# A change to a kernel

A Trainium2 kernel in raw Bass. Each change is traced through the code before it is run; then its result is given, and at the end why.

## The inputs

From the reference program:

~~~python
kernel_name = 'mk_seq_preln_d1_jaxref_r4_a13de0'
~~~

The reference program's inputs, by name, type and shape:

~~~text
L0_attn_x: float32 [32, 512, 256]
L0_attn_W_charge: float32 [1, 256]
L0_attn_b_charge: float32 [1]
L0_attn_W_shell: float32 [64, 256]
L0_attn_b_shell: float32 [64]
L0_attn_omega: float32 [32, 64]
L0_attn_rff_bias: float32 [32]
L0_attn_W_combine: float32 [64, 320]
L0_attn_W_v: float32 [256, 256]
L0_attn_b_v: float32 [256]
L0_attn_W_out: float32 [256, 256]
L0_attn_b_out: float32 [256]
L0_attn_log_temp: float32 []
L0_ffn_slot_init: float32 [64, 256]
L0_ffn_slot_scale: float32 [64, 1]
L0_ffn_w1: float32 [128, 512]
L0_ffn_b1: float32 [128]
L0_ffn_w2: float32 [64, 128]
L0_ffn_b2: float32 [64]
L0_ffn_gru_wih: float32 [768, 256]
L0_ffn_gru_whh: float32 [768, 256]
L0_ffn_gru_bih: float32 [768]
L0_ffn_gru_bhh: float32 [768]
L0_ffn_wv: float32 [256, 256]
L0_ffn_bv: float32 [256]
L0_ffn_wo: float32 [256, 256]
L0_ffn_bo: float32 [256]
L0_ffn_tau: float32 [1]
~~~

## The kernel

This version passes the check below. Parts that the changes do not touch are left out, as marked.

~~~python
import numpy as np
import concourse.bass as bass
from concourse import mybir
from contextlib import ExitStack
B, N, D = 32, 512, 256
S, H, R, C = 64, 128, 32, 64
ORDER = 4
FP = mybir.dt.float32
BF = mybir.dt.bfloat16
ALU = mybir.AluOpType
ACT = mybir.ActivationFunctionType
AX = mybir.AxisListType
MAGIC = 12582912.0
TWO_PI = 6.283185307179586
PI_HI = 6.28125
PI_LO = TWO_PI - PI_HI
PI_CLAMP = 3.1415925
FEATS = 353
class Queues:
    def __init__(self, nc, ctx):
        self.nc, self.ctx = nc, ctx
        self.lists = {k: [] for k in ("pe", "act", "dve", "pool", "sp")}
        self.sems, self.counts, self.at, self.seen = {}, {}, {}, {}
    def sem(self, name):
        if name not in self.sems:
            self.sems[name] = self.ctx.enter_context(self.nc.semaphore("s_" + name))
            self.counts[name] = 0
        return self.sems[name]
    def need(self, eng, *products):
        for name, n in products:
            if n < 0:
                continue
            sem, value = self.at[(name, n)]
            if self.seen.get((eng, sem), 0) >= value:
                continue
            self.seen[(eng, sem)] = value
            s = self.sems[sem]
            self.lists[eng].append(lambda e, s=s, v=value: e.wait_ge(s, v))
    def put(self, eng, fn, name=None, n=0, sem=None, by=1):
        if name is None:
            self.lists[eng].append(fn)
            return
        sem = sem or name
        s = self.sem(sem)
        self.counts[sem] += by
        self.at[(name, n)] = (sem, self.counts[sem])
        self.lists[eng].append(lambda e: fn(e).then_inc(s, by))
class Banks:
    def __init__(self, q, tensors):
        self.q, self.tensors, self.n = q, tensors, 0
        self.freed = [None] * len(tensors)
    def take(self):
        i = self.n % len(self.tensors)
        self.n += 1
        if self.n > len(self.tensors):
            assert self.freed[i] is not None, "taken again before its reader is queued"
            self.q.need("pe", self.freed[i])
        self.freed[i] = None
        return i, self.tensors[i]
def build(nc, a, out):
    ctx = ExitStack()
    with ctx:
        q = Queues(nc, ctx)
        need, put = q.need, q.put
        def sb(name, shape, dt=FP):
            return ctx.enter_context(nc.sbuf_tensor(name, shape, dt))
        banks = [ctx.enter_context(nc.psum_tensor(f"ps{i}", [128, 512], FP)) for i in range(8)]
        T = Banks(q, banks[0:2])
        L = Banks(q, banks[2:4])
        G = Banks(q, banks[4:7])
        O = Banks(q, banks[7:8])
        ident = sb("ident", [128, 128])
        identb = sb("identb", [128, 128], BF)
        maskb = sb("maskb", [128, 128], BF)
        ones = sb("ones", [128, 128])
        W1 = sb("W1", [128, 2, FEATS])
        biasM = sb("biasM", [128, FEATS])
        biasC = sb("biasC", [128, 2, R])
        wc = sb("wc", [128, 3, C])
        wcs = sb("wcs", [128, 3])
        U = sb("U", [128, N])
        Wk = sb("Wk", [128, N])
        w1a = sb("w1a", [128, 2, H])
        b1 = sb("b1", [128, 1])
# ... lines 85 to 87 left out
        GH = sb("GH", [128, 6, S])
        HN = sb("HN", [128, 2, S])
        bihn = sb("bihn", [128, 6])
        S0 = sb("S0", [128, 2, S])
        Wvo = sb("Wvo", [128, 2, D])
        bSV = sb("bSV", [128, D])
        half = sb("half", [128, 8])
        scr = sb("scr", [128, 64])
        NX = 6
        X = sb("X", [128, NX, 4, D])
        stats = sb("stats", [128, 2, 4, 6])
        mv = sb("mv", [128, 2, 4, 2])
        rs = sb("rs", [128, 2, 3, 4])
        xn = sb("xn", [128, 2, 4, D])
        xnT = sb("xnT", [128, 2, 2, N])
        VS = sb("VS", [128, 4, 4, FEATS])
        tg = sb("tg", [128, 2, 4, 2 * R])
        tg2 = sb("tg2", [128, 2, 4, 2 * R])
        qq = sb("qq", [128, 2, 4, 4])
        n2 = sb("n2", [128, 2, 2, 4])
        tp = sb("tp", [128, 2, 4, 5, 64])
        tpT = sb("tpT", [128, 2, 3, N])
        QT = sb("QT", [128, 2, N])
        KT = sb("KT", [128, 2, N])
        nmax = sb("nmax", [128, 8])
        rsum = sb("rsum", [128, 8])
        rinv = sb("rinv", [128, 8])
        E = sb("E", [128, 3, N])
        ET = sb("ET", [128, 2, N])
        NY = 6
        x1 = sb("x1", [128, NY, 4, D])
        stats2 = sb("stats2", [128, 2, 4, 6])
        mv2 = sb("mv2", [128, 2, 4, 2])
        rs2 = sb("rs2", [128, 2, 3, 4])
        xm = sb("xm", [128, 4, 4, D])
        xmT = sb("xmT", [128, 2, 2, N])
        hT = sb("hT", [128, 2, N])
        lg = sb("lg", [128, 2, 2, 4, S])
        m8 = sb("m8", [128, 2, 4, 8])
        asum = sb("asum", [128, 2, 2, 4])
        AL = sb("AL", [128, 2, 4, 2, S])
        alt = sb("alt", [128, 2, S])
        rw = sb("rw", [128, S])
        GI = sb("GI", [128, 2, 2, 2, S])
        grz = sb("grz", [128, 4, 2, S])
        gn = sb("gn", [128, 2, 2, S])
        gt = sb("gt", [128, 2, 2, S])
        SN = sb("SN", [128, 2, 2, S])
        SV = sb("SV", [128, 2, D])
        aT = sb("aT", [128, 2, N])
        wv_n = x1[:, 0, 0:2, :]
        woT = x1[:, 0, 2:4, :]
        fwv = x1[:, 1, 0:2, :]
        fwoT = x1[:, 1, 2:4, :]
        whh = x1[:, 2:4, :, :].rearrange("p a t d -> p (a t d)")[:, 0:2 * 3 * D].rearrange("p (c n) -> p c n", c=2)
        stg = x1[:, 4, :, :].rearrange("p t d -> p (t d)")
        bvc = stg[:, 0:2]
        boutr = stg[0:1, 8:8 + D]
        fbvc = stg[:, 2:4]
        fbor = stg[0:1, 264:264 + D]
        wsh = stg[0:64, 520:776]
        omT = stg[0:64, 776:808]
        bshc = stg[0:64, 808:809]
        brow = stg[0:1, 812:812 + 65]
        rbB = stg[:, 880:912]
        mslot = stg[:, 912:914]
        bhh = stg[:, 914:920]
        ltb = stg[:, 920:921]
        taub = stg[:, 921:922]
        tmp8 = stg[:, 922:938]
        stg2 = x1[:, 5, :, :].rearrange("p t d -> p (t d)")
        w1b = stg2[:, 0:2 * H].rearrange("p (c n) -> p c n", c=2)
        sscale = stg2[:, 256:320]
        bcA = stg2[:, 320:320 + 256].rearrange("p (c n) -> p c n", c=2)
        bcB = stg2[:, 576:576 + 256].rearrange("p (c n) -> p c n", c=2)
        bcS = stg2[0:64, 832:960]
        b2raw = stg2[:, 960:1024]
        def load(dst, src, eng="sp"):
            put(eng, lambda e, d=dst, s=src: e.dma_start(d, s), "w" if eng == "sp" else "wf", 0, by=16)
        def loadf(dst, src):
            load(dst, src, "act")
        def chunks(ap, c=2):
            return ap.rearrange("(c p) n -> p c n", c=c)
        def load_x(b):
            need("sp", ("x1", b - NX))
            put("sp", lambda e, b=b: e.dma_start(X[:, b % NX, :, :], a["x"][b].rearrange("(t p) d -> p t d", p=128)),
                "x", b, sem=f"x{b % NX}", by=16)
        load_x(0)
        load_x(1)
        load(wv_n, chunks(a["W_v"]))
        load(woT, chunks(a["W_outT"]))
        load(wsh, a["W_shell"])
        load(omT, a["omegaT"])
        load(bshc, a["b_shell"].rearrange("(p a) -> p a", a=1))
        load(brow[:, 0:64], a["b_shell"].rearrange("(a n) -> a n", a=1))
        load(brow[:, 64:65], a["b_charge"].rearrange("(a n) -> a n", a=1))
        load(W1[:, :, 256:321], chunks(a["W_scT"]))
        load(bvc, a["b_v"])
        load(boutr, a["b_out"].rearrange("(a n) -> a n", a=1))
# ... lines 187 to 210 left out
        chain = [0]
        def pool(fn, last=None):
            if chain[0]:
                need("pool", ("cp", chain[0] - 1))
            put("pool", fn, "cp", chain[0])
            chain[0] += 1
# ... lines 217 to 226 left out
        pool(lambda e: e.memset(half[:, :], -0.5))
        def stat(src, t, src_p, b, st, m, tag):
            d = b % 2
            need("dve", src_p, (tag + "_n", b - 2))
            put("dve", lambda e: e.bn_stats(st[:, d, t, :], src[:, t, :]), tag + "_s", 4 * b + t)
            need("dve", (tag + "_s", 4 * b + t))
            put("dve", lambda e: e.bn_aggr(m[:, d, t, :], st[:, d, t, :]), tag + "_a", 4 * b + t)
        def norm(src, src_p, b, m, r, dst, tag, war):
            d = b % 2
            need("pool", (tag + "_a", 4 * b + 3), src_p)
            put("pool", lambda e: e.tensor_scalar(r[:, d, 1, :], m[:, d, :, 1], 1e-5, None, ALU.add), tag + "_v", b)
            need("pool", (tag + "_v", b))
            put("pool", lambda e: e.tensor_tensor(r[:, d, 0, :], r[:, d, 1, :], half[:, 0:4], ALU.pow), tag + "_r", b)
            need("pool", (tag + "_r", b))
            put("pool", lambda e: e.tensor_tensor(r[:, d, 1, :], m[:, d, :, 0], r[:, d, 0, :], ALU.mult),
                tag + "_m", b)
            need("pool", (tag + "_m", b))
            put("pool", lambda e: e.tensor_scalar(r[:, d, 2, :], r[:, d, 1, :], -1.0, None, ALU.mult), tag + "_m2", b)
            need("pool", (tag + "_m2", b), *war)
            for t in range(4):
                put("pool", lambda e, t=t: e.tensor_scalar(dst[:, t, :], src[:, t, :], r[:, d, 0, t:t + 1],
                                                           r[:, d, 2, t:t + 1], ALU.mult, ALU.add),
                    *((tag + "_n", b) if t == 3 else ()))
        def norm1(k):
            for b in (2 * k, 2 * k + 1):
                for t in range(4):
                    stat(X[:, b % NX, :, :], t, ("x", b), b, stats, mv, "ln")
                    if t % 2:
                        yield
                norm(X[:, b % NX, :, :], ("x", b), b, mv, rs, xn[:, b % 2, :, :], "ln", [("xnT", 2 * (b - 2) + 1)])
                yield
        need("pool", ("cp", chain[0] - 1))
        need("dve", ("cp", chain[0] - 1))
        for _ in norm1(0):
# ... lines 261 to 286 left out
        pool(lambda e: e.tensor_copy(bcS, bshc.broadcast_to([64, 128])))
        setup_pool = ("cp", chain[0] - 1)
        dch = [0]
        def dve(fn):
            if dch[0]:
                need("dve", ("cd", dch[0] - 1))
            put("dve", fn, "cd", dch[0])
            dch[0] += 1
        need("dve", setup_pool, ("w", 0))
        dve(lambda e: e.reciprocal(t8(8), t8(4)))
        dve(lambda e: e.tensor_scalar(U[:, :], U[:, :], tmp8[:, 8:9], None, ALU.mult))
        for c in range(2):
            dve(lambda e, c=c: e.tensor_scalar(wc[:, c, :], wc[:, c, :], wcs[:, c:c + 1], None, ALU.mult))
        dve(lambda e: e.tensor_scalar(wc[0:64, 2, :], wc[0:64, 2, :], wcs[0:64, 2:3], None, ALU.mult))
        setup_dve = ("cd", dch[0] - 1)
        dve(lambda e: e.tensor_scalar(tg[:, 0, 0, 0:R], rbB, 1.0 / TWO_PI, MAGIC, ALU.mult, ALU.add))
        dve(lambda e: e.tensor_scalar(tg[:, 0, 0, 0:R], tg[:, 0, 0, 0:R], MAGIC, None, ALU.subtract))
        dve(lambda e: e.scalar_tensor_tensor(tg[:, 0, 1, 0:R], tg[:, 0, 0, 0:R], -PI_HI, rbB, ALU.mult, ALU.add))
        dve(lambda e: e.scalar_tensor_tensor(biasC[:, 1, :], tg[:, 0, 0, 0:R], -PI_LO, tg[:, 0, 1, 0:R],
                                             ALU.mult, ALU.add))
        dve(lambda e: e.tensor_scalar(biasC[:, 0, :], biasC[:, 1, :], TWO_PI / 4, None, ALU.add))
        def setup_mm(w, steps, evac, extra=None):
            i, p = G.take()
            for s, (l, r) in enumerate(steps):
                last = s == len(steps) - 1
                m, n = l.shape[-1], r.shape[-1]
                fn = lambda e, p=p, l=l, r=r, s=s, last=last, m=m, n=n: e.matmul(
                    p[0:m, 0:n], l, r, start=s == 0, stop=last)
                if last:
                    put("pe", fn, "sm", q.counts.get("sm", 0))
                else:
                    put("pe", fn)
            need("dve", ("sm", q.counts["sm"] - 1))
            dve(lambda e, p=p: evac(e, p))
            G.freed[i] = ("cd", dch[0] - 1)
        need("pe", setup_pool, setup_dve, ("w", 0))
        for c in range(2):
            cs = slice(c * 128, c * 128 + 128)
            setup_mm(D, [(wv_n[:, k, cs], woT[:, k, :]) for k in range(2)],
                     lambda e, p, c=c: e.tensor_copy(W1[:, c, 0:256], p[:, 0:256]))
            setup_mm(R, [(wsh[:, cs], omT)], lambda e, p, c=c: e.tensor_copy(W1[:, c, 321:353], p[:, 0:R]))
        setup_mm(D, [(bcA[:, k, :], woT[:, k, :]) for k in range(2)] + [(ones[0:1, :], boutr)],
                 lambda e, p: e.tensor_copy(biasM[:, 0:256], p[:, 0:256]))
        setup_mm(R, [(bcS, omT)], lambda e, p: e.tensor_copy(biasM[:, 321:353], p[:, 0:R]))
        setup_mm(65, [(ones[0:1, :], brow[:, 0:65])], lambda e, p: e.tensor_copy(biasM[:, 256:321], p[:, 0:65]))
        ready = ("cd", dch[0] - 1)
        for eng in ("pe", "act", "pool"):
            need(eng, ready)
        def slot_setup():
            need("pool", ("wf", 0))
            pool(lambda e: e.tensor_scalar(t8(6), taub, -1.0, None, ALU.mult))
            pool(lambda e: e.tensor_tensor(t8(6), taub, t8(6), ALU.subtract))
            pool(lambda e: e.tensor_scalar(t8(7), taub, 0.0, None, ALU.max))
            pool(lambda e: e.tensor_scalar(t8(7), t8(7), 2.0, None, ALU.mult))
            pool(lambda e: e.tensor_tensor(t8(7), t8(7), taub, ALU.subtract))
            pool(lambda e: e.tensor_scalar(t8(7), t8(7), 0.1, None, ALU.add))
            pool(lambda e: e.tensor_tensor(S0[:, :, :], S0[:, :, :],
                                           sscale.unsqueeze(1).broadcast_to([128, 2, S]), ALU.mult))
            pool(lambda e: e.tensor_copy(bcB, fbvc.unsqueeze(2).broadcast_to([128, 2, 128])))
            pool_done = ("cp", chain[0] - 1)
            need("dve", pool_done, ("wf", 0))
            dve(lambda e: e.reciprocal(t8(9), t8(7)))
            dve(lambda e: e.tensor_scalar(w2[:, :], w2[:, :], t8(9), None, ALU.mult))
            dve(lambda e: e.tensor_scalar(b2[:, :], b2raw, t8(9), None, ALU.mult))
            dve(lambda e: e.tensor_reduce(mslot, S0[:, :, :], AX.X, ALU.add))
            dve(lambda e: e.tensor_scalar(mslot, mslot, 1.0 / S, None, ALU.mult))
            dve(lambda e: e.tensor_tensor(bhh[:, 0:4], bhh[:, 0:4], bihn[:, 0:4], ALU.add))
            yield
            need("pe", pool_done, ("cd", dch[0] - 1), ("wf", 0))
            for c in range(2):
                cs = slice(c * 128, c * 128 + 128)
                setup_mm(D, [(fwv[:, k, cs], fwoT[:, k, :]) for k in range(2)],
                         lambda e, p, c=c: e.tensor_copy(Wvo[:, c, :], p[:, 0:256]))
                yield
            setup_mm(D, [(bcB[:, k, :], fwoT[:, k, :]) for k in range(2)] + [(ones[0:1, :], fbor)],
                     lambda e, p: e.tensor_copy(bSV[:, :], p[:, 0:256]))
            yield
            setup_mm(1, [(w1b[:, k, :], mslot[:, k:k + 1]) for k in range(2)],
                     lambda e, p: e.tensor_tensor(b1[:, :], b1[:, :], p[:, 0:1], ALU.add))
            yield
            for j in range(6):
                setup_mm(S, [(whh[:, k, j * 128:j * 128 + 128], S0[:, k, :]) for k in range(2)],
                         lambda e, p, j=j: e.tensor_scalar(GH[:, j, :], p[:, 0:S], bhh[:, j:j + 1], None, ALU.add))
                if j % 2:
                    yield
            dve(lambda e: e.tensor_scalar(HN[:, :, :], GH[:, 4:6, :], 0.5, None, ALU.mult))
            for eng in ("pe", "act", "pool"):
                need(eng, ("cd", dch[0] - 1))
            yield
        def transposed(srcs, p_src, width, evac_eng, evac, name, n):
            i, p = T.take()
            need("pe", *p_src)
            for j, s in enumerate(srcs):
                m = s.shape[-1]
                fn = lambda e, j=j, s=s, m=m, p=p: e.transpose(p[0:m, j * 128:j * 128 + 128], s, ident[:, :])
                put("pe", fn, *((name + "_t", n) if j == len(srcs) - 1 else ()))
            need(evac_eng, (name + "_t", n))
            put(evac_eng, lambda e, p=p: evac(e, p), name, n)
            T.freed[i] = (name, n)
        def norm2(b):
            norm(x1[:, b % NY, :, :], ("x1", b), b, mv2, rs2, xm[:, b % 4, :, :], "lm",
                 [("xmT", 2 * (b - 4) + 1), ("gi_mm", b - 4)])
        def front(k):
            bs = (2 * k, 2 * k + 1)
            for b in bs:
                d = b % 2
                for c in range(2):
                    need("act", ("vs_mm", 4 * (b - 2) + 3))
                    transposed([xn[:, d, t, c * 128:c * 128 + 128] for t in range(4)], [("ln_n", b)], 512, "act",
                               lambda e, p, c=c, d=d: e.activation(xnT[:, d, c, :], p[:, :], ACT.Copy),
                               "xnT", 2 * b + c)
                yield
            for b in bs:
                d = b % 2
                for t in range(4):
                    i, p = G.take()
                    need("pe", ("xnT", 2 * b + 1))
                    for c in range(2):
                        put("pe", lambda e, c=c, t=t, p=p, d=d: e.matmul(
                            p[:, 0:FEATS], xnT[:, d, c, t * 128:t * 128 + 128], W1[:, c, :],
                            start=c == 0, stop=c == 1), *(("vs_mm", 4 * b + t) if c else ()))
                    need("dve", ("vs_mm", 4 * b + t), ("av", 4 * (b - 4) + 3), ("trig", b // 2 - 2), ("q2", b // 2 - 2))
                    put("dve", lambda e, t=t, p=p, b=b: e.tensor_tensor(VS[:, b % 4, t, :], p[:, 0:FEATS],
                                                                       biasM[:, :], ALU.add), "vs", 4 * b + t)
                    G.freed[i] = ("vs", 4 * b + t)
                    if t == 1:
                        yield
                yield
            v0 = (2 * k) % 4
            VP = VS[:, v0:v0 + 2, :, :]
# ... lines 417 to 472 left out
        def combine(k):
            bs = (2 * k, 2 * k + 1)
            for b in bs:
                d = b % 2
                tv = tp[:, d, :, :, :].rearrange("p t m r -> p t (m r)")
                for j in range(3):
                    w = 128 if j < 2 else 64
                    need("act", ("phi", k - 1))
                    transposed([tv[:, t, j * 128:j * 128 + w] for t in range(4)], [("tp", b)], 512, "act",
                               lambda e, p, j=j, w=w, d=d: e.activation(tpT[0:w, d, j, :], p[0:w, :], ACT.Copy),
                               "tpT", 3 * b + j)
                    if j == 1:
                        yield
                yield
            i, p = G.take()
            for j in range(3):
                w = 128 if j < 2 else 64
                for b in bs:
                    d = b % 2
                    need("pe", ("tpT", 3 * b + j))
                    put("pe", lambda e, j=j, w=w, p=p, d=d: e.matmul(
                        p[64 * d:64 * d + C, :], wc[0:w, j, :], tpT[0:w, d, j, :], start=j == 0, stop=j == 2),
                        *(("phi", k) if j == 2 and b == bs[1] else ()))
            need("dve", ("phi", k), ("lg_mm", 8 * (k - 2) + 7))
            put("dve", lambda e, p=p: e.tensor_tensor(QT[:, k % 2, :], p[:, :], U[:, :], ALU.mult), "QT", k)
            put("dve", lambda e, p=p: e.tensor_tensor(KT[:, k % 2, :], p[:, :], Wk[:, :], ALU.mult), "KT", k)
            G.freed[i] = ("KT", k)
            yield
        def attn(k):
            banks_of = {}
            rows = [(b, i) for b in (2 * k, 2 * k + 1) for i in range(4)]
            def logits(b, i):
                r = 4 * b + i
                w = (i + 1) * 128
                bi, p = L.take()
                need("pe", ("KT", k))
                h = slice(64 * (b % 2), 64 * (b % 2) + 64)
                put("pe", lambda e: e.matmul(p[:, 0:w], QT[h, k % 2, i * 128:w], KT[h, k % 2, 0:w],
                                             start=True, stop=False, skip_group_check=True))
                put("pe", lambda e: e.matmul(p[:, i * 128:w], identb[:, :], maskb[:, :], start=False, stop=True,
                                             skip_group_check=True), "lg_mm", r)
                need("dve", ("lg_mm", r), ("E", r - 8))
                put("dve", lambda e: e.tensor_reduce(nmax[:, r % 8:r % 8 + 1], p[:, 0:w], AX.X, ALU.max,
                                                     negate=True), "nmax", r)
                banks_of[r] = (bi, p)
            def expo(b, i):
                r = 4 * b + i
                w = (i + 1) * 128
                bi, p = banks_of[r]
                need("act", ("nmax", r), ("ET_t", r - 3), ("av", r - 8))
                put("act", lambda e: e.activation(E[:, r % 3, 0:w], p[:, 0:w], ACT.Exp,
                                                  bias=nmax[:, r % 8:r % 8 + 1],
                                                  accum_out=rsum[:, r % 8:r % 8 + 1]), "E", r)
                L.freed[bi] = ("E", r)
            def probs(b, i):
                r = 4 * b + i
                w = (i + 1) * 128
                need("act", ("av_mm", r - 2))
                transposed([E[:, r % 3, j * 128:j * 128 + 128] for j in range(i + 1)], [("E", r)], w, "act",
                           lambda e, p: e.activation(ET[:, r % 2, 0:w], p[:, 0:w], ACT.Copy), "ET", r)
            def values(b, i):
                r = 4 * b + i
                bi, p = O.take()
                need("pe", ("ET", r), ("vs", 4 * b + 3))
                for j in range(i + 1):
                    put("pe", lambda e, j=j: e.matmul(p[:, 0:D], ET[:, r % 2, j * 128:j * 128 + 128],
                                                      VS[:, b % 4, j, 0:256], start=j == 0, stop=j == i),
                        *(("av_mm", r) if j == i else ()))
                need("dve", ("E", r))
                put("dve", lambda e: e.reciprocal(rinv[:, r % 8:r % 8 + 1], rsum[:, r % 8:r % 8 + 1]), "rinv", r)
                need("dve", ("av_mm", r), ("rinv", r), ("st", b - NY))
                put("dve", lambda e: e.scalar_tensor_tensor(
                    x1[:, b % NY, i, :], p[:, 0:D], rinv[:, r % 8:r % 8 + 1], X[:, b % NX, i, :],
                    ALU.mult, ALU.add), "av", r)
                O.freed[bi] = ("av", r)
                if i == 3:
                    q.at[("x1", b)] = q.at[("av", r)]
            for n in range(len(rows) + 4):
                if 1 <= n <= len(rows):
# ... lines 552 to 557 left out
                    values(*rows[n - 3])
                if n >= 4:
                    b, i = rows[n - 4]
                    stat(x1[:, b % NY, :, :], i, ("av", 4 * b + i), b, stats2, mv2, "lm")
                    if i == 3:
                        norm2(b)
                yield
        def back(k):
            bs = (2 * k, 2 * k + 1)
            for b in bs:
                d = b % 2
                for c in range(2):
                    need("act", ("h_mm", b - 2))
                    transposed([xm[:, b % 4, t, c * 128:c * 128 + 128] for t in range(4)], [("lm_n", b)], 512, "act",
                               lambda e, p, c=c, d=d: e.activation(xmT[:, d, c, :], p[:, :], ACT.Copy),
                               "xmT", 2 * b + c)
                yield
            held = []
            for b in bs:
                d = b % 2
                i, p = G.take()
                held.append((i, p))
                need("pe", ("xmT", 2 * b + 1))
                for c in range(2):
                    put("pe", lambda e, c=c, p=p, d=d: e.matmul(p[:, :], w1a[:, c, :], xmT[:, d, c, :],
                                                              start=c == 0, stop=c == 1),
                        *(("h_mm", b) if c else ()))
# ... lines 585 to 665 left out
        def slots(k):
# ... lines 667 to 707 left out
            put("pool", lambda e: e.tensor_tensor(
                gt[:, :, :, :], S0[:, :, :].unsqueeze(2).broadcast_to([128, 2, 2, S]), gn[:, :, :, :],
                ALU.subtract), "hd", k)
            yield
            need("dve", ("hd", k))
            put("dve", lambda e: e.scalar_tensor_tensor(fl(gt[:, :, :, :]), fl(grz[:, 2:4, :, :]), 1.0,
                                                        fl(gt[:, :, :, :]), ALU.add, ALU.mult), "hz", k)
            need("dve", ("hz", k), ("sv_mm", k - 1))
            put("dve", lambda e: e.scalar_tensor_tensor(fl(SN[:, :, :, :]), fl(gt[:, :, :, :]), 0.5,
                                                        fl(gn[:, :, :, :]), ALU.mult, ALU.add), "sn", k)
            need("act", ("of_mm", 4 * (k - 2) + 3))
            transposed([AL[:, k % 2, t, :, :].rearrange("p b s -> p (b s)") for t in range(4)],
                       [("am", 2 * k + 1)], 512, "act",
                       lambda e, p: e.activation(aT[:, k % 2, :], p[:, :], ACT.Copy), "aT", k)
            yield
            i3, p3 = G.take()
            need("pe", ("sn", k))
            for c in range(2):
                put("pe", lambda e, c=c: e.matmul(p3[:, 0:D], SN[:, c, :, :].rearrange("p b s -> p (b s)"),
                                                  Wvo[:, c, :], start=c == 0, stop=c == 1),
                    *(("sv_mm", k) if c else ()))
            need("dve", ("sv_mm", k), ("of_mm", 4 * (k - 2) + 3))
            put("dve", lambda e: e.tensor_tensor(SV[:, k % 2, :], p3[:, 0:D], bSV[:, :], ALU.add), "sv", k)
            G.freed[i3] = ("sv", k)
            yield
            for b in (2 * k, 2 * k + 1):
                h = slice(64 * (b % 2), 64 * (b % 2) + 64)
                for t in (0, 2):
                    bi, p = G.take()
                    need("pe", ("aT", k), ("sv", k))
                    for u in range(2):
                        put("pe", lambda e, t=t + u, u=u, p=p, h=h: e.matmul(
                            p[:, u * D:u * D + D], aT[h, k % 2, t * 128:t * 128 + 128], SV[h, k % 2, :],
                            start=True, stop=True), *(("of_mm", 2 * b + t // 2) if u else ()))
                    need("dve", ("of_mm", 2 * b + t // 2), ("lm_n", b))
                    xv = x1[:, b % NY, t:t + 2, :]
                    put("dve", lambda e, xv=xv, p=p: e.tensor_tensor(
                        xv, p[:, :].rearrange("p (t d) -> p t d", t=2), xv, ALU.add), "fin", 2 * b + t // 2)
                    G.freed[bi] = ("fin", 2 * b + t // 2)
                    if t == 0:
                        yield
                need("sp", ("fin", 2 * b + 1))
                put("sp", lambda e, b=b: e.dma_start(out[b].rearrange("(t p) d -> p t d", p=128), x1[:, b % NY, :, :]),
                    "st", b, sem=f"st{b % NY}", by=16)
                yield
        NP = B // 2
        for it in range(NP + 3):
            work = [(kind, stage(it - lag)) for kind, stage, lag in
                    (("F", front, 0), ("C", combine, 0), ("N", norm1, -1), ("A", attn, 1), ("B", back, 2), ("S", slots, 3))
                    if 0 <= it - lag < NP]
            if it == 0:
                work.append(("W", slot_setup()))
            turns = sorted((START[kind] + (END[kind] - START[kind]) * (j + 0.5) / CHUNKS[kind], n)
                           for n, (kind, _) in enumerate(work) for j in range(CHUNKS[kind]))
            for _, n in turns:
                next(work[n][1])
            for kind, g in work:
                assert next(g, "end") == "end", kind
            for b in (2 * it + 4, 2 * it + 5):
                if b < B:
                    load_x(b)
        need("sp", *[("st", b) for b in range(B)])
        block = ctx.enter_context(nc.Block())
        @block.sync
        def _(e):
            for fn in q.lists["sp"]:
                fn(e)
        @block.gpsimd
        def _(e):
            for fn in q.lists["pool"]:
                fn(e)
        @block.scalar
        def _(e):
            for fn in q.lists["act"]:
                fn(e)
        @block.vector
        def _(e):
            for fn in q.lists["dve"]:
                fn(e)
        @block.tensor
        def _(e):
            for fn in q.lists["pe"]:
                fn(e)
PAUSE = 1
CHUNKS = dict(F=11, C=5, N=6, A=12, B=11 + PAUSE, S=10, W=9)
START = dict(W=0.0, F=0.0, C=0.8, N=0.4, A=0.0, B=0.0, S=0.0)
END = dict(W=1.0, F=0.6, C=1.0, N=0.8, A=1.0, B=1.0, S=1.0)
def kernel(**inputs):
    import concourse.bacc as bacc
    from concourse.bass_utils import run_bass_kernel_spmd
    g = {k: np.asarray(v) for k, v in inputs.items()}
    at, ff = "L0_attn_", "L0_ffn_"
    con = np.ascontiguousarray
    ramp = np.arange(N, dtype=np.float64) - (N - 1) / 2
    arrays = {
        "x": g[at + "x"],
        "b_charge": g[at + "b_charge"],
        "W_shell": g[at + "W_shell"],
        "W_scT": con(np.concatenate([g[at + "W_shell"], g[at + "W_charge"]]).T),
        "b_shell": g[at + "b_shell"],
        "omegaT": con(g[at + "omega"].T),
        "rff_bias": g[at + "rff_bias"],
        "W_combineT": con(g[at + "W_combine"].T),
        "W_v": g[at + "W_v"],
        "b_v": con(g[at + "b_v"].reshape(2, 128).T),
        "W_outT": con(g[at + "W_out"].T),
        "b_out": g[at + "b_out"],
        "log_temp": con(g[at + "log_temp"].reshape(1)),
        "decay": np.stack([np.exp(-0.03 * ramp), np.exp(0.03 * ramp)]).astype(np.float32),
        "slot_initT": con(g[ff + "slot_init"].T),
        "slot_scale": con(g[ff + "slot_scale"].reshape(-1)),
        "w1T": con(g[ff + "w1"].T),
        "b1": g[ff + "b1"],
        "w2T": con(g[ff + "w2"].T),
        "b2": g[ff + "b2"],
        "gru_wihT": con(g[ff + "gru_wih"].T),
        "gru_whhT": con(g[ff + "gru_whh"].T),
        "gru_bih": con(g[ff + "gru_bih"].reshape(6, 128).T),
        "gru_bhh": con(g[ff + "gru_bhh"].reshape(6, 128).T),
        "wv": g[ff + "wv"],
        "bv": con(g[ff + "bv"].reshape(2, 128).T),
        "woT": con(g[ff + "wo"].T),
        "bo": g[ff + "bo"],
        "tau": g[ff + "tau"],
    }
    nc = bacc.Bacc("TRN2", target_bir_lowering=False, num_devices=1)
    aps = {k: nc.dram_tensor("in_" + k, v.shape, mybir.dt.from_np(v.dtype), kind="ExternalInput").ap()
           for k, v in arrays.items()}
    out = nc.dram_tensor("out_x", (B, N, D), FP, kind="ExternalOutput").ap()
    build(nc, aps, out)
    r = run_bass_kernel_spmd(nc, [{"in_" + k: v for k, v in arrays.items()}], core_ids=[0])
    return r.results[0]["out_x"]
~~~

## The check

Each version is built for the chip and then run in the instruction-level simulator with its race detector on. The run must end, and the outputs must be finite and agree with the reference within bounds. A version can fail by a data race, a semaphore race, a deadlock, NaN or inf, wrong values, a read of memory that it has not written, or a refusal by the build. The simulator fills memory that was never written with NaN and refuses most reads of bytes that still belong to an earlier tile.

## Change 1, to the kernel above

~~~diff
--- before.py
+++ after.py
@@ -7,6 +7,7 @@
 ORDER = 4
 FP = mybir.dt.float32
 BF = mybir.dt.bfloat16
+FR = mybir.dt.float32r
 ALU = mybir.AluOpType
 ACT = mybir.ActivationFunctionType
 AX = mybir.AxisListType
@@ -15,7 +16,7 @@
 PI_HI = 6.28125
 PI_LO = TWO_PI - PI_HI
 PI_CLAMP = 3.1415925
-FEATS = 353
+FEATS = 354
 class Queues:
     def __init__(self, nc, ctx):
         self.nc, self.ctx = nc, ctx
@@ -73,7 +74,8 @@
         identb = sb("identb", [128, 128], BF)
         maskb = sb("maskb", [128, 128], BF)
         ones = sb("ones", [128, 128])
-        W1 = sb("W1", [128, 2, FEATS])
+        W1h = sb("W1h", [128, 2, FEATS], FR)
+        W1l = sb("W1l", [128, 2, FEATS], FR)
         biasM = sb("biasM", [128, FEATS])
         biasC = sb("biasC", [128, 2, R])
         wc = sb("wc", [128, 3, C])
@@ -92,30 +94,30 @@
         Wvo = sb("Wvo", [128, 2, D])
         bSV = sb("bSV", [128, D])
         half = sb("half", [128, 8])
-        scr = sb("scr", [128, 64])
-        NX = 6
+        NX = 10
         X = sb("X", [128, NX, 4, D])
         stats = sb("stats", [128, 2, 4, 6])
         mv = sb("mv", [128, 2, 4, 2])
         rs = sb("rs", [128, 2, 3, 4])
         xn = sb("xn", [128, 2, 4, D])
-        xnT = sb("xnT", [128, 2, 2, N])
+        xh = sb("xh", [128, 2, 2, N], FR)
+        xl = sb("xl", [128, 2, 2, N], FR)
         VS = sb("VS", [128, 4, 4, FEATS])
         tg = sb("tg", [128, 2, 4, 2 * R])
         tg2 = sb("tg2", [128, 2, 4, 2 * R])
         qq = sb("qq", [128, 2, 4, 4])
         n2 = sb("n2", [128, 2, 2, 4])
         tp = sb("tp", [128, 2, 4, 5, 64])
-        tpT = sb("tpT", [128, 2, 3, N])
-        QT = sb("QT", [128, 2, N])
-        KT = sb("KT", [128, 2, N])
+        tpT2 = sb("tpT2", [64, 2, N])
+        QS = sb("QS", [128, 2, N], FR)
+        KS = sb("KS", [128, 2, N], FR)
+        Ql = sb("Ql", [128, N], FR)
+        Kl = sb("Kl", [128, N], FR)
         nmax = sb("nmax", [128, 8])
         rsum = sb("rsum", [128, 8])
         rinv = sb("rinv", [128, 8])
         E = sb("E", [128, 3, N])
         ET = sb("ET", [128, 2, N])
-        NY = 6
-        x1 = sb("x1", [128, NY, 4, D])
         stats2 = sb("stats2", [128, 2, 4, 6])
         mv2 = sb("mv2", [128, 2, 4, 2])
         rs2 = sb("rs2", [128, 2, 3, 4])
@@ -133,14 +135,22 @@
         gn = sb("gn", [128, 2, 2, S])
         gt = sb("gt", [128, 2, 2, S])
         SN = sb("SN", [128, 2, 2, S])
-        SV = sb("SV", [128, 2, D])
-        aT = sb("aT", [128, 2, N])
-        wv_n = x1[:, 0, 0:2, :]
-        woT = x1[:, 0, 2:4, :]
-        fwv = x1[:, 1, 0:2, :]
-        fwoT = x1[:, 1, 2:4, :]
-        whh = x1[:, 2:4, :, :].rearrange("p a t d -> p (a t d)")[:, 0:2 * 3 * D].rearrange("p (c n) -> p c n", c=2)
-        stg = x1[:, 4, :, :].rearrange("p t d -> p (t d)")
+        SVS = sb("SVS", [128, 2, D], FR)
+        SVl = sb("SVl", [128, D], FR)
+        AS = sb("AS", [128, 2, N], FR)
+        aTl = sb("aTl", [128, N], FR)
+        def own(d):
+            return slice(64 * d, 64 * d + 64)
+        def oth(d):
+            return own(1 - d)
+        def tpT(d, j):
+            return xmT[:, d, j, :] if j < 2 else tpT2[:, d, :]
+        wv_n = X[:, 4, 0:2, :]
+        woT = X[:, 4, 2:4, :]
+        fwv = X[:, 5, 0:2, :]
+        fwoT = X[:, 5, 2:4, :]
+        whh = X[:, 6:8, :, :].rearrange("p a t d -> p (a t d)")[:, 0:2 * 3 * D].rearrange("p (c n) -> p c n", c=2)
+        stg = X[:, 8, :, :].rearrange("p t d -> p (t d)")
         bvc = stg[:, 0:2]
         boutr = stg[0:1, 8:8 + D]
         fbvc = stg[:, 2:4]
@@ -155,13 +165,15 @@
         ltb = stg[:, 920:921]
         taub = stg[:, 921:922]
         tmp8 = stg[:, 922:938]
-        stg2 = x1[:, 5, :, :].rearrange("p t d -> p (t d)")
+        stg2 = X[:, 9, :, :].rearrange("p t d -> p (t d)")
         w1b = stg2[:, 0:2 * H].rearrange("p (c n) -> p c n", c=2)
         sscale = stg2[:, 256:320]
         bcA = stg2[:, 320:320 + 256].rearrange("p (c n) -> p c n", c=2)
         bcB = stg2[:, 576:576 + 256].rearrange("p (c n) -> p c n", c=2)
         bcS = stg2[0:64, 832:960]
         b2raw = stg2[:, 960:1024]
+        W1 = VS[:, 3, 0:2, :]
+        setup_done = []
         def load(dst, src, eng="sp"):
             put(eng, lambda e, d=dst, s=src: e.dma_start(d, s), "w" if eng == "sp" else "wf", 0, by=16)
         def loadf(dst, src):
@@ -169,7 +181,9 @@
         def chunks(ap, c=2):
             return ap.rearrange("(c p) n -> p c n", c=c)
         def load_x(b):
-            need("sp", ("x1", b - NX))
+            need("sp", ("st", b - NX))
+            if 4 <= b < NX:
+                need("sp", *setup_done)
             put("sp", lambda e, b=b: e.dma_start(X[:, b % NX, :, :], a["x"][b].rearrange("(t p) d -> p t d", p=128)),
                 "x", b, sem=f"x{b % NX}", by=16)
         load_x(0)
@@ -293,6 +307,8 @@
             put("dve", fn, "cd", dch[0])
             dch[0] += 1
         need("dve", setup_pool, ("w", 0))
+        dve(lambda e: e.memset(W1[:, :, 353:354], 0.0))
+        dve(lambda e: e.memset(biasM[:, 353:354], 0.0))
         dve(lambda e: e.reciprocal(t8(8), t8(4)))
         dve(lambda e: e.tensor_scalar(U[:, :], U[:, :], tmp8[:, 8:9], None, ALU.mult))
         for c in range(2):
@@ -329,6 +345,8 @@
                  lambda e, p: e.tensor_copy(biasM[:, 0:256], p[:, 0:256]))
         setup_mm(R, [(bcS, omT)], lambda e, p: e.tensor_copy(biasM[:, 321:353], p[:, 0:R]))
         setup_mm(65, [(ones[0:1, :], brow[:, 0:65])], lambda e, p: e.tensor_copy(biasM[:, 256:321], p[:, 0:65]))
+        dve(lambda e: e.tensor_copy(W1h[:, :, :], W1))
+        dve(lambda e: e.tensor_tensor(W1l[:, :, :], W1, W1h[:, :, :].bitcast(FP), ALU.subtract))
         ready = ("cd", dch[0] - 1)
         for eng in ("pe", "act", "pool"):
             need(eng, ready)
@@ -372,6 +390,7 @@
             dve(lambda e: e.tensor_scalar(HN[:, :, :], GH[:, 4:6, :], 0.5, None, ALU.mult))
             for eng in ("pe", "act", "pool"):
                 need(eng, ("cd", dch[0] - 1))
+            setup_done.extend([("cd", dch[0] - 1), ("cp", chain[0] - 1)])
             yield
         def transposed(srcs, p_src, width, evac_eng, evac, name, n):
             i, p = T.take()
@@ -383,8 +402,9 @@
             need(evac_eng, (name + "_t", n))
             put(evac_eng, lambda e, p=p: evac(e, p), name, n)
             T.freed[i] = (name, n)
+            return i, p
         def norm2(b):
-            norm(x1[:, b % NY, :, :], ("x1", b), b, mv2, rs2, xm[:, b % 4, :, :], "lm",
+            norm(X[:, b % NX, :, :], ("x1", b), b, mv2, rs2, xm[:, b % 4, :, :], "lm",
                  [("xmT", 2 * (b - 4) + 1), ("gi_mm", b - 4)])
         def front(k):
             bs = (2 * k, 2 * k + 1)
@@ -392,19 +412,24 @@
                 d = b % 2
                 for c in range(2):
                     need("act", ("vs_mm", 4 * (b - 2) + 3))
-                    transposed([xn[:, d, t, c * 128:c * 128 + 128] for t in range(4)], [("ln_n", b)], 512, "act",
-                               lambda e, p, c=c, d=d: e.activation(xnT[:, d, c, :], p[:, :], ACT.Copy),
-                               "xnT", 2 * b + c)
+                    i, p = transposed([xn[:, d, t, c * 128:c * 128 + 128] for t in range(4)], [("ln_n", b)], 512,
+                                      "act", lambda e, p, c=c, d=d: e.activation(xh[:, d, c, :], p[:, :], ACT.Copy),
+                                      "xnT", 2 * b + c)
+                    need("dve", ("xnT", 2 * b + c), ("vs_mm", 4 * (b - 2) + 3))
+                    put("dve", lambda e, c=c, d=d, p=p: e.tensor_tensor(
+                        xl[:, d, c, :], p[:, :], xh[:, d, c, :].bitcast(FP), ALU.subtract), "xl", 2 * b + c)
+                    T.freed[i] = ("xl", 2 * b + c)
                 yield
             for b in bs:
                 d = b % 2
                 for t in range(4):
                     i, p = G.take()
-                    need("pe", ("xnT", 2 * b + 1))
-                    for c in range(2):
-                        put("pe", lambda e, c=c, t=t, p=p, d=d: e.matmul(
-                            p[:, 0:FEATS], xnT[:, d, c, t * 128:t * 128 + 128], W1[:, c, :],
-                            start=c == 0, stop=c == 1), *(("vs_mm", 4 * b + t) if c else ()))
+                    need("pe", ("xnT", 2 * b + 1), ("xl", 2 * b + 1))
+                    parts = [(x, w, c) for c in range(2) for x, w in ((xh, W1h), (xh, W1l), (xl, W1h))]
+                    for j, (x, w, c) in enumerate(parts):
+                        put("pe", lambda e, x=x, w=w, c=c, j=j, t=t, p=p, d=d: e.matmul(
+                            p[:, 0:FEATS], x[:, d, c, t * 128:t * 128 + 128], w[:, c, :],
+                            start=j == 0, stop=j == 5), *(("vs_mm", 4 * b + t) if j == 5 else ()))
                     need("dve", ("vs_mm", 4 * b + t), ("av", 4 * (b - 4) + 3), ("trig", b // 2 - 2), ("q2", b // 2 - 2))
                     put("dve", lambda e, t=t, p=p, b=b: e.tensor_tensor(VS[:, b % 4, t, :], p[:, 0:FEATS],
                                                                        biasM[:, :], ALU.add), "vs", 4 * b + t)
@@ -477,9 +502,9 @@
                 tv = tp[:, d, :, :, :].rearrange("p t m r -> p t (m r)")
                 for j in range(3):
                     w = 128 if j < 2 else 64
-                    need("act", ("phi", k - 1))
+                    need("act", ("phi", k - 1), ("Ql", k - 1), ("Kl", k - 1), ("h_mm", b - 4))
                     transposed([tv[:, t, j * 128:j * 128 + w] for t in range(4)], [("tp", b)], 512, "act",
-                               lambda e, p, j=j, w=w, d=d: e.activation(tpT[0:w, d, j, :], p[0:w, :], ACT.Copy),
+                               lambda e, p, j=j, w=w, d=d: e.activation(tpT(d, j)[0:w, :], p[0:w, :], ACT.Copy),
                                "tpT", 3 * b + j)
                     if j == 1:
                         yield
@@ -491,12 +516,31 @@
                     d = b % 2
                     need("pe", ("tpT", 3 * b + j))
                     put("pe", lambda e, j=j, w=w, p=p, d=d: e.matmul(
-                        p[64 * d:64 * d + C, :], wc[0:w, j, :], tpT[0:w, d, j, :], start=j == 0, stop=j == 2),
+                        p[64 * d:64 * d + C, :], wc[0:w, j, :], tpT(d, j)[0:w, :], start=j == 0, stop=j == 2),
                         *(("phi", k) if j == 2 and b == bs[1] else ()))
-            need("dve", ("phi", k), ("lg_mm", 8 * (k - 2) + 7))
-            put("dve", lambda e, p=p: e.tensor_tensor(QT[:, k % 2, :], p[:, :], U[:, :], ALU.mult), "QT", k)
-            put("dve", lambda e, p=p: e.tensor_tensor(KT[:, k % 2, :], p[:, :], Wk[:, :], ALU.mult), "KT", k)
-            G.freed[i] = ("KT", k)
+            QF, KF = xmT[:, 0, 0, :], xmT[:, 0, 1, :]
+            need("dve", ("phi", k))
+            put("dve", lambda e, p=p: e.tensor_tensor(QF, p[:, :], U[:, :], ALU.mult), "QF", k)
+            put("dve", lambda e, p=p: e.tensor_tensor(KF, p[:, :], Wk[:, :], ALU.mult), "KF", k)
+            G.freed[i] = ("KF", k)
+            need("act", ("lg_mm", 8 * (k - 1) + 7))
+            for full, hi, name in ((QF, QS, "Q"), (KF, KS, "K")):
+                need("act", (name + "F", k))
+                for d in range(2):
+                    put("act", lambda e, d=d, full=full, hi=hi: e.activation(hi[own(d), d, :], full[own(d), :], ACT.Copy),
+                        *((name + "h", k) if d else ()))
+            for full, hi, lo, name, eng in ((KF, KS, Kl, "K", "dve"), (QF, QS, Ql, "Q", "dve")):
+                need(eng, (name + "h", k))
+                for d in range(2):
+                    put(eng, lambda e, d=d, full=full, hi=hi, lo=lo: e.tensor_tensor(
+                        lo[own(d), :], full[own(d), :], hi[own(d), d, :].bitcast(FP), ALU.subtract),
+                        *((name + "l", k) if d else ()))
+            need("sp", ("Qh", k))
+            for d in range(2):
+                put("sp", lambda e, d=d: e.dma_start(QS[oth(d), d, :].bitcast(FP), QS[own(d), d, :].bitcast(FP)), "qk", k, by=16)
+            need("sp", ("Kl", k))
+            for d in range(2):
+                put("sp", lambda e, d=d: e.dma_start(KS[oth(d), d, :].bitcast(FP), Kl[own(d), :].bitcast(FP)), "qk", k, by=16)
             yield
         def attn(k):
             banks_of = {}
@@ -505,10 +549,12 @@
                 r = 4 * b + i
                 w = (i + 1) * 128
                 bi, p = L.take()
-                need("pe", ("KT", k))
-                h = slice(64 * (b % 2), 64 * (b % 2) + 64)
-                put("pe", lambda e: e.matmul(p[:, 0:w], QT[h, k % 2, i * 128:w], KT[h, k % 2, 0:w],
+                need("pe", ("qk", k), ("Kh", k), ("Ql", k))
+                d, wide = b % 2, max(w, 256)
+                put("pe", lambda e: e.matmul(p[:, 0:wide], QS[:, d, i * 128:w], KS[:, d, 0:wide],
                                              start=True, stop=False, skip_group_check=True))
+                put("pe", lambda e: e.matmul(p[:, 0:wide], Ql[own(d), i * 128:w], KS[own(d), d, 0:wide],
+                                             start=False, stop=False, skip_group_check=True))
                 put("pe", lambda e: e.matmul(p[:, i * 128:w], identb[:, :], maskb[:, :], start=False, stop=True,
                                              skip_group_check=True), "lg_mm", r)
                 need("dve", ("lg_mm", r), ("E", r - 8))
@@ -540,9 +586,9 @@
                         *(("av_mm", r) if j == i else ()))
                 need("dve", ("E", r))
                 put("dve", lambda e: e.reciprocal(rinv[:, r % 8:r % 8 + 1], rsum[:, r % 8:r % 8 + 1]), "rinv", r)
-                need("dve", ("av_mm", r), ("rinv", r), ("st", b - NY))
+                need("dve", ("av_mm", r), ("rinv", r), ("ln_n", b))
                 put("dve", lambda e: e.scalar_tensor_tensor(
-                    x1[:, b % NY, i, :], p[:, 0:D], rinv[:, r % 8:r % 8 + 1], X[:, b % NX, i, :],
+                    X[:, b % NX, i, :], p[:, 0:D], rinv[:, r % 8:r % 8 + 1], X[:, b % NX, i, :],
                     ALU.mult, ALU.add), "av", r)
                 O.freed[bi] = ("av", r)
                 if i == 3:
@@ -558,7 +604,7 @@
                     values(*rows[n - 3])
                 if n >= 4:
                     b, i = rows[n - 4]
-                    stat(x1[:, b % NY, :, :], i, ("av", 4 * b + i), b, stats2, mv2, "lm")
+                    stat(X[:, b % NX, :, :], i, ("av", 4 * b + i), b, stats2, mv2, "lm")
                     if i == 3:
                         norm2(b)
                 yield
@@ -567,7 +613,7 @@
             for b in bs:
                 d = b % 2
                 for c in range(2):
-                    need("act", ("h_mm", b - 2))
+                    need("act", ("h_mm", b - 2), ("Ql", min(k + 1, B // 2 - 1)), ("Kl", min(k + 1, B // 2 - 1)))
                     transposed([xm[:, b % 4, t, c * 128:c * 128 + 128] for t in range(4)], [("lm_n", b)], 512, "act",
                                lambda e, p, c=c, d=d: e.activation(xmT[:, d, c, :], p[:, :], ACT.Copy),
                                "xmT", 2 * b + c)
@@ -715,10 +761,20 @@
             need("dve", ("hz", k), ("sv_mm", k - 1))
             put("dve", lambda e: e.scalar_tensor_tensor(fl(SN[:, :, :, :]), fl(gt[:, :, :, :]), 0.5,
                                                         fl(gn[:, :, :, :]), ALU.mult, ALU.add), "sn", k)
-            need("act", ("of_mm", 4 * (k - 2) + 3))
-            transposed([AL[:, k % 2, t, :, :].rearrange("p b s -> p (b s)") for t in range(4)],
-                       [("am", 2 * k + 1)], 512, "act",
-                       lambda e, p: e.activation(aT[:, k % 2, :], p[:, :], ACT.Copy), "aT", k)
+            need("act", ("of_mm", 4 * (k - 1) + 3))
+            ti, tpb = transposed([AL[:, k % 2, t, :, :].rearrange("p b s -> p (b s)") for t in range(4)],
+                                 [("am", 2 * k + 1)], 512, "act",
+                                 lambda e, p: e.activation(AS[own(0), 0, :], p[own(0), :], ACT.Copy), "aT", k)
+            put("act", lambda e: e.activation(AS[own(1), 1, :], tpb[own(1), :], ACT.Copy), "aTh", k)
+            need("dve", ("aTh", k))
+            for d in range(2):
+                put("dve", lambda e, d=d: e.tensor_tensor(aTl[own(d), :], tpb[own(d), :],
+                                                          AS[own(d), d, :].bitcast(FP), ALU.subtract),
+                    *(("aTl", k) if d else ()))
+            T.freed[ti] = ("aTl", k)
+            need("sp", ("aTl", k))
+            for d in range(2):
+                put("sp", lambda e, d=d: e.dma_start(AS[oth(d), d, :].bitcast(FP), aTl[own(d), :].bitcast(FP)), "as", k, by=16)
             yield
             i3, p3 = G.take()
             need("pe", ("sn", k))
@@ -726,29 +782,45 @@
                 put("pe", lambda e, c=c: e.matmul(p3[:, 0:D], SN[:, c, :, :].rearrange("p b s -> p (b s)"),
                                                   Wvo[:, c, :], start=c == 0, stop=c == 1),
                     *(("sv_mm", k) if c else ()))
-            need("dve", ("sv_mm", k), ("of_mm", 4 * (k - 2) + 3))
-            put("dve", lambda e: e.tensor_tensor(SV[:, k % 2, :], p3[:, 0:D], bSV[:, :], ALU.add), "sv", k)
+            SVF = fl(gt[:, :, :, :])
+            need("dve", ("sv_mm", k), ("sn", k))
+            put("dve", lambda e: e.tensor_tensor(SVF, p3[:, 0:D], bSV[:, :], ALU.add), "sv", k)
             G.freed[i3] = ("sv", k)
+            need("act", ("sv", k))
+            for d in range(2):
+                put("act", lambda e, d=d: e.activation(SVS[own(d), d, :], SVF[own(d), :], ACT.Copy),
+                    *(("SVh", k) if d else ()))
+            need("sp", ("SVh", k))
+            for d in range(2):
+                put("sp", lambda e, d=d: e.dma_start(SVS[oth(d), d, :].bitcast(FP), SVS[own(d), d, :].bitcast(FP)), "as", k, by=16)
+            need("dve", ("SVh", k))
+            for d in range(2):
+                put("dve", lambda e, d=d: e.tensor_tensor(SVl[own(d), :], SVF[own(d), :],
+                                                          SVS[own(d), d, :].bitcast(FP), ALU.subtract),
+                    *(("SVl", k) if d else ()))
             yield
             for b in (2 * k, 2 * k + 1):
-                h = slice(64 * (b % 2), 64 * (b % 2) + 64)
+                d = b % 2
                 for t in (0, 2):
                     bi, p = G.take()
-                    need("pe", ("aT", k), ("sv", k))
+                    need("pe", ("as", k), ("SVl", k))
                     for u in range(2):
-                        put("pe", lambda e, t=t + u, u=u, p=p, h=h: e.matmul(
-                            p[:, u * D:u * D + D], aT[h, k % 2, t * 128:t * 128 + 128], SV[h, k % 2, :],
-                            start=True, stop=True), *(("of_mm", 2 * b + t // 2) if u else ()))
+                        put("pe", lambda e, t=t + u, u=u, p=p, d=d: e.matmul(
+                            p[:, u * D:u * D + D], AS[:, d, t * 128:t * 128 + 128], SVS[:, d, :],
+                            start=True, stop=False))
+                        put("pe", lambda e, t=t + u, u=u, p=p, d=d: e.matmul(
+                            p[:, u * D:u * D + D], AS[own(d), d, t * 128:t * 128 + 128], SVl[own(d), :],
+                            start=False, stop=True), *(("of_mm", 2 * b + t // 2) if u else ()))
                     need("dve", ("of_mm", 2 * b + t // 2), ("lm_n", b))
-                    xv = x1[:, b % NY, t:t + 2, :]
+                    xv = X[:, b % NX, t:t + 2, :]
                     put("dve", lambda e, xv=xv, p=p: e.tensor_tensor(
                         xv, p[:, :].rearrange("p (t d) -> p t d", t=2), xv, ALU.add), "fin", 2 * b + t // 2)
                     G.freed[bi] = ("fin", 2 * b + t // 2)
                     if t == 0:
                         yield
                 need("sp", ("fin", 2 * b + 1))
-                put("sp", lambda e, b=b: e.dma_start(out[b].rearrange("(t p) d -> p t d", p=128), x1[:, b % NY, :, :]),
-                    "st", b, sem=f"st{b % NY}", by=16)
+                put("sp", lambda e, b=b: e.dma_start(out[b].rearrange("(t p) d -> p t d", p=128), X[:, b % NX, :, :]),
+                    "st", b, sem=f"st{b % NX}", by=16)
                 yield
         NP = B // 2
         for it in range(NP + 3):
@@ -757,8 +829,7 @@
                     if 0 <= it - lag < NP]
             if it == 0:
                 work.append(("W", slot_setup()))
-            turns = sorted((START[kind] + (END[kind] - START[kind]) * (j + 0.5) / CHUNKS[kind], n)
-                           for n, (kind, _) in enumerate(work) for j in range(CHUNKS[kind]))
+            turns = sorted((at, n) for n, (kind, _) in enumerate(work) for at in PLACES[kind])
             for _, n in turns:
                 next(work[n][1])
             for kind, g in work:
@@ -789,9 +860,10 @@
             for fn in q.lists["pe"]:
                 fn(e)
 PAUSE = 1
-CHUNKS = dict(F=11, C=5, N=6, A=12, B=11 + PAUSE, S=10, W=9)
-START = dict(W=0.0, F=0.0, C=0.8, N=0.4, A=0.0, B=0.0, S=0.0)
-END = dict(W=1.0, F=0.6, C=1.0, N=0.8, A=1.0, B=1.0, S=1.0)
+def spread(a, b, n):
+    return [a + (b - a) * (j + 0.5) / n for j in range(n)]
+PLACES = dict(F=spread(0, 0.6, 11), C=spread(0.8, 1, 5), N=spread(0.4, 0.8, 6), A=spread(0, 1, 12),
+              B=spread(0, 1, 12), S=spread(0, 1, 10), W=spread(0, 1, 9))
 def kernel(**inputs):
     import concourse.bacc as bacc
     from concourse.bass_utils import run_bass_kernel_spmd
~~~

### Trace

1. The hunks, in order.
   - `FR` is added and `FEATS` becomes 354.
   - `W1` becomes `W1h`/`W1l`.
   - `scr` goes. `NX` becomes 10. `xnT` becomes `xh`/`xl`, and `tpT` becomes `tpT2` plus the `xmT` alias.
   - `QT`/`KT` become `QS`, `KS`, `Ql`, `Kl`. `x1` goes. `SV`/`aT` become `SVS`, `SVl`, `AS`, `aTl`.
   - Staging moves to X slots 4 to 9, and `W1` becomes a view of `VS[:, 3, 0:2, :]`.
   - `load_x` waits on `st` and `setup_done`.
   - Setup gains memsets and the weight split.
   - `front`, `combine`, `logits`, `values`, `back` and `slots` use split operands. New semaphores include `xl`, `QF`, `KF`, `Qh`, `Kh`, `Ql`, `Kl`, `qk`, `aTh`, `aTl`, `as`, `SVh`, `SVl`.
   - `PLACES` replaces `CHUNKS`, `START` and `END`.

2. Space, bytes per partition. The old total, taking the three hidden declarations as about 6656 (w2, b2 and a 2x768 fp32 gate weight), adds up to about 209972. Changes: X +16384, x1 -24576, W1 pair +2840, VS +64, biasM +4, scr -256, xl +8192, tpT -8192, Ql and Kl +4096, SVl +1024, aTl +2048. The net is +1628, giving about 211600. The limit is about 208 KiB, so it fits by about 1.2 KiB, subject to the hidden sizes and padding.

3. Does staging in X meet live data? Slots 4 to 9 hold it. `load_x(0)` and `load_x(1)` use slots 0 and 1. The loop's first loads are b=4,5 at the end of `it`=0, with `need("sp", *setup_done)`. `slot_setup` has 1+2+1+1+3+1 = 9 yields and `W=spread(0,1,9)` takes nine, so the `extend` before the ninth yield has run. The last `cd` follows every setup matmul through its evacuation. Hidden loads presumably fetch b=2,3, into slots that hold no staging.

4. `W1` in VS slot 3: columns 0:256 and 321:353 come from evacuations, 256:321 from the DMA under `("w", 0)`, and 353 from `memset`. `W1h` and `W1l` copy it in the `cd` chain. The first VS slot 3 write is b=3. It waits for `vs_mm`, and PE waited for `ready`. All 354 columns are defined; 354*4 = 1416 bytes fits one bank. `biasM` column 353 is set too.

5. X ring. `values` now overwrites X in place. Its readers are the DVE statistics and the pool norm; the latter is covered by `("ln_n", b)`. `fin` waits for `lm_n`. For b=10, at `it`=3, `need("sp", ("st", 0))` finds slots(0) queued in that same iteration. `x0` and `st0` increments for b=0 and b=10 are separated by that wait. The removed `("st", b - NY)` guarded only the old buffer.

6. `front`. The act copy writes `xh` after `vs_mm` of b-2. DVE then reads the same T bank only after `xnT`, so there is no bank collision. `T.freed[i] = ("xl", ...)` makes the next transpose wait for the later reader. Six matmuls form hi·hi, hi·lo and lo·hi, with start at j=0 and stop at j=5. Dropping lo·lo is tiny.

7. The `xmT` alias, middle trip k=5, b=10. The tpT write waits for `h_mm` 6, queued by back(3) near place 0.21, while combine starts at 0.82. `phi` 5 waits for every `tpT`; `QF`/`KF` then overwrite `xmT[:, 0]` after `phi`. The next `xmT` writer is back(4) at `it`=6, which waits for `Ql` 5 and `Kl` 5. Act's own reads of QF and KF finished before those. First trip: back(0) waits for `Ql` 1, queued at `it`=1. Last: back(15) uses min(16, 15)=15, already queued. Combine(1) waits for `Ql` 0 and `Kl` 0. Every trip is ordered.

8. Are `QS`, `KS` safe as single copies? Act waits for `lg_mm` 8(k-1)+7. Attn(k-1) puts row 7 by about place 0.71, and the Q/K block is in combine's fifth part at 0.98, so the key exists. `Ql`/`Kl` writes and both DMA pairs follow `Qh`/`Kh`, hence that wait.

9. `qk` counts 4x16 = 64 per k, so `("qk", k)` is 64(k+1). The Trainium skill's DMA page warns that two DMAs in flight on one semaphore can satisfy a partial wait. Here the wait is for the whole total of 64(k+1). Group k+1 is issued after `Qh` k+1, after `lg_mm` of k, after PE passed `qk` k. No later increment can fill the count.

10. Logit values. `QS[own]` and `QS[oth]` are both Q hi; `KS[own]` is K hi and `KS[oth]` is K lo. The 128-row product gives hi·hi + hi·lo, and `Ql·Kh` adds the third term. `wide` = 256 for i=0 reads keys already written and fills columns 128:256, which softmax does not read. The mask lands on `i*128:w` with start off, over bits set by the first matmul. The row slice starts at 0 or 64, a legal row group. PE takes `qk`, `Kh` and `Ql`, covering all writers.

11. `slots`: `AS[own]` is hi and `AS[oth]` is lo; `SVS` holds hi twice; `SVl` supplies the last term. `as` also gains 64 per k. The next group follows `aTl` k+1, after act's wait for `of_mm` 4k+3, after PE's `as` k wait. The writes of `AS`, `aTl`, `SVS` and `SVl` all follow that same act wait. `T.freed[ti]` becomes `("aTl", k)`, covering both engines' bank reads.

12. `SVF` borrows `gt`. Within slots(k), it is written after `sn` k. The later readers are act `SVh` and DVE `SVl`. Does the next `gt` writer in slots(k+1) wait for `SVl` k? The printed `hd` put has its waits in the left-out lines 667 to 707. PE in slots(k) waits for `SVl` before `of_mm`, and act and DVE work of slots(k+1) queues behind `SVh` and `SVl`; a `gn` built by that work carries the ordering. The left-out lines decide this, so it remains a risk, not a finding.

13. Legality. Ql, Kl, SVl and aTl subtractions have both inputs at the same start partition, 0 or 64. PSUM appears at most once as an input. DMAs touch SBUF only and use `bitcast(FP)` on both sides; since the skill says a float32r destination casts and a cast needs GpSimd, the bitcast keeps them plain copies on SP. Whether the builder objects to a float32r matmul reading bytes moved as fp32, the Trainium skill does not say. The data are already rounded.

14. Deadlock: `need` looks up entries already put, so each wait points backward in the generation order, and SP's extra waits obey it as well. Combine still yields 5 times and attn 12; the places match the old formula, so the assertions on leftovers hold.

15. Weighing. No printed line yields a certain fault. The riskiest new access is `SVF` over `gt`, whose closing wait is partly unseen. Next is the `xmT` reuse, closed by `("Ql", min(k + 1, B // 2 - 1))` and `("h_mm", b - 4)`. Tight space and builder rules on float32r follow. The forecast is a pass.

Verdict before the run: it passes the check (chance of passing: 72 in 100).

### Result

The version passed the check.

## Why change 1 passed

A near version failed with a data race:

~~~text
RaceCondition: Serialization hazard (Pool instruction with Q7 core 4 reading SBUF partitions 64-79 then Pool instruction with Q7 core 0 reading SBUF partitions 64-79): the earlier instruction is Pool instruction #81 and engine Pool is only synchronized with Pool instructions through #77 when the current instruction issues; two Q7 cores both reading, or both writing, the same 16 SBUF partitions at the same time can corrupt data and hang the Pool engine (seen on trn2 hardware). Make the Pool engine wait for the earlier instruction's completion before it issues the current one.
Earlier instruction:
[cut]
~~~

From that version to this one:

~~~diff
--- before.py
+++ after.py
@@ -530,5 +530,5 @@
                     put("act", lambda e, d=d, full=full, hi=hi: e.activation(hi[own(d), d, :], full[own(d), :], ACT.Copy),
                         *((name + "h", k) if d else ()))
-            for full, hi, lo, name, eng in ((KF, KS, Kl, "K", "dve"), (QF, QS, Ql, "Q", "pool")):
+            for full, hi, lo, name, eng in ((KF, KS, Kl, "K", "dve"), (QF, QS, Ql, "Q", "dve")):
                 need(eng, (name + "h", k))
                 for d in range(2):
~~~

The easiest place to break was the engine choice for the Q low part: `(QF, QS, Ql, "Q", "dve")`. Its second trip, d=1, works on `own(1)`, partitions 64 to 127. The near version had `"pool"` there.

The rule comes from the message and the settled core counting: Q7 cores are counted from an operand's start partition, and two cores reading, or both writing, the same 16 partitions need a completion wait or an explicit drain between them. For an operand starting at 64, core 0 reads 64-79. In a 128-partition instruction starting at 0, core 4 reads them. The message names core 4, then core 0, with Pool waited only through #77 while the earlier instruction is #81. The later one is therefore likely the d=1 subtraction. The earlier is likely one of `norm`'s 128-partition `tensor_scalar` pieces, since only the t == 3 piece is named and `need(eng, (name + "h", k))` waits on act, not on Pool's own work.

With `"dve"` both subtractions leave Pool. Every Pool instruction printed in the passing version starts at partition 0, so each core keeps its own 16 partitions. Of the other half-partition work, `Kl`, `aTl`, `SVl` and the high copies are on DVE or act.

The trace in hindsight. The forecast was right. No single step decided it; steps 7 to 11 close the alias, reuse and shared-semaphore risks by printed waits. Step 13 checks start partitions and PSUM inputs of the `Ql` and `Kl` subtractions but never asks which engine runs them, so the near version's hazard went unexamined.

False: step 1, "`values`, `back` and `slots` use split operands". `values` still multiplies unsplit `ET` and `VS` and changes only its buffer and waits; `back` shows only added waits.

The space sum recounts: net +1628, total 211600 with the guessed 6656 hidden bytes. Step 3 guessed the loads of b=2,3; step 8's place 0.71 and step 12 rest on left-out lines. For this check the result settles the `gt` reuse, the space and the float32r operands; on a chip, not run.

To carry over. When half-partition work such as `own(1)` is assigned to an engine, check whether that engine is Pool: an operand starting at 64 next to 128-partition Pool instructions puts two Q7 cores on the same 16 partitions, and where both read or both write them, needs a Pool completion wait or an explicit drain between them.
